# A change to a kernel

A Trainium2 kernel in raw Bass. Each change is traced through the code before it is run; then its result is given, and at the end why.

## The inputs

From the reference program:

~~~python
kernel_name = 'mk_sandwich_d1_jaxref_r8_29bc3e'
~~~

The reference program's inputs, by name, type and shape:

~~~text
L0_attn_hidden_states: float32 [2, 1024, 512]
L0_attn_w_in: float32 [1284, 512]
L0_attn_conv_w: float32 [768, 4]
L0_attn_conv_b: float32 [768]
L0_attn_A_log: float32 [4]
L0_attn_D: float32 [4]
L0_attn_dt_bias: float32 [4]
L0_attn_w_out: float32 [512, 512]
L0_attn_ln1_w: float32 [512]
L0_attn_ln2_w: float32 [512]
L0_attn_gate_w: float32 [1792, 512]
L0_attn_up_w: float32 [1792, 512]
L0_attn_down_w: float32 [512, 1792]
L0_ffn_lora_A: float32 [8, 16, 512]
L0_ffn_lora_B: float32 [8, 512, 16]
L0_ffn_W: float32 [512, 512]
L0_ffn_bias: float32 [512]
L0_ffn_lora_weights: float32 [8]
~~~

## The kernel

This version passes the check below. Parts that the changes do not touch are left out, as marked.

~~~python
from contextlib import ExitStack
import concourse.bass as bass
from concourse import mybir
F32 = mybir.dt.float32
F32R = mybir.dt.float32r
ALU = mybir.AluOpType
ACT = mybir.ActivationFunctionType
P = 128
EPS = 1e-5
BATCH, SEQ, D_MODEL = 2, 1024, 512
HEADS, STATE, TAPS = 4, 128, 4
D_INNER = 512
D_PROJ = 2 * D_INNER + 2 * P + HEADS
# ... lines 14 to 16 left out
KD = D_MODEL // P
TILES = 4
BT = TILES * P
BLOCKS = BATCH * SEQ // BT
CPB = TILES // BATCH
CW = CPB * P
FT = INTER // P
# ... lines 24 to 29 left out
NG = len(IN_GROUPS)
IN_AT = [[9, 10], [0, 1, 2], [3, 4, 5], [6, 7, 8]]
CONV_AT = [[], [1], [2, 3, 4], [5, 6]]
SEED = 2
def is_last(j):
    return isinstance(j, int) and j == BLOCKS
class Signal:
    def __init__(self, nc, ctx, name, per, seeded=True):
        self.sem = ctx.enter_context(nc.semaphore(name))
        self.per = per
        self.base = SEED if seeded else 0
    def at(self, block, n=None):
        return (block + self.base) * self.per + (self.per if n is None else n)
    def seed(self, engine, done=0):
        engine.sem_inc(self.sem, (self.base + done) * self.per)
def waits_apart(engine, passed):
    engine.sem_inc(passed, 1)
def sandwich_program(nc, x, w_in, w_out, conv_w, conv_b, a_log, d_skip, dt_bias, ln1, ln2, gate, up, down,
# ... lines 48 to 58 stand in the diff
        def psum(name):
            return ctx.enter_context(nc.psum_tensor(name, [P, 512], F32))
# ... lines 61 to 67 stand in the diff
        zt_hi, zt_lo = (v[:, 0:KD * BT].rearrange("p (k t) -> p k t", k=KD) for v in turned)
        raw = sb("raw", [P, CONV, BATCH, TAPS - 1 + CW])
        CX = CONV * BT
        cx = sb("cx", [P, 2 * CX])
        ZS = HEADS * BT
        zs = sb("zs", [P, 2 * ZS])
        xr = sb("xr", [P, TILES, D_MODEL])
        xb32 = sb("xb32", [P, 2, P])
        b_hi, b_lo = sb("b_hi", [P, P], F32R), sb("b_lo", [P, P], F32R)
        xb_hi, xb_lo = sb("xb_hi", [P, 2, 2, P], F32R), sb("xb_lo", [P, 2, 2, P], F32R)
        c_hi, c_lo = sb("c_hi", [P, HEADS, P], F32R), sb("c_lo", [P, HEADS, P], F32R)
        r_hi, r_lo = sb("r_hi", [P, HEADS, P], F32R), sb("r_lo", [P, HEADS, P], F32R)
        dec = sb("dec", [P, HEADS, P])
        ecs = sb("ecs", [P, HEADS, P])
        mdt = sb("mdt", [P, HEADS, P])
        att32 = sb("att32", [P, HEADS, P])
        att_hi, att_lo = sb("att_hi", [P, 2, HEADS, P], F32R), sb("att_lo", [P, 2, HEADS, P], F32R)
        cp32 = sb("cp32", [P, HEADS, P])
        cp_hi, cp_lo = sb("cp_hi", [P, 2, HEADS, P], F32R), sb("cp_lo", [P, 2, HEADS, P], F32R)
        xs32 = sb("xs32", [P, HEADS, P])
        xs_hi, xs_lo = sb("xs_hi", [P, HEADS, P], F32R), sb("xs_lo", [P, HEADS, P], F32R)
        state = sb("state", [P, BATCH, HEADS, P])
        s_hi, s_lo = sb("s_hi", [P, 2, HEADS, P], F32R), sb("s_lo", [P, 2, HEADS, P], F32R)
        y32 = sb("y32", [P, HEADS, P])
        y_hi, y_lo = sb("y_hi", [P, HEADS, P], F32R), sb("y_lo", [P, HEADS, P], F32R)
# ... lines 93 to 98 stand in the diff
        mhalf = sb("mhalf", [P, TILES])
        bn = sb("bn", [P, TILES, 6])
        mv = sb("mv", [P, TILES, 2])
        lt = sb("lt", [P, 8, TILES])
        lz = sb("lz", [P, 2, TILES])
        lnk = sb("lnk", [P, BLOCKS * 2 * TILES])
        DH = TILES * HEADS
        dtt = sb("dtt", [P, 8, DH])
        dtv, a_hi, a_lo = sb("dtv", [P, DH]), sb("a_hi", [P, DH], F32R), sb("a_lo", [P, DH])
        wd = sb("wd", [P, HEADS])
        p_in = [psum("p_in0"), psum("p_in1")]
        p_tr, p_d, p_s, p_y, p_st, p_o = (psum(n) for n in ("p_tr", "p_d", "p_s", "p_y", "p_st", "p_o"))
        ln1_in, par_in, wout_in = (sig(n, 1, False) for n in ("ln1_in", "par_in", "wout_in"))
        win_in = [sig(f"win_in{k}", 1, False) for k in range(KD)]
# ... lines 113 to 118 stand in the diff
            sig(n, 1, False) for n in ("zeroed", "win_scaled", "wi_hi_made", "wi_lo_made", "wi_lo_pool", "wo_hi_made",
                                       "wo_lo_made", "neg_a_made"))
        dve = {n: sig(n, per) for n, per in dict(
            bn_made=TILES, mean_var=TILES, normed=TILES, zt_lo_made=TILES, tap=4 * CONV, hist=1,
            dt_abs=1, dt_step=14, dt_tail=4, dt_ready=1, xb_copied=4, xb_lo_made=4, wd_made=4, xs_made=4,
            t1=4, t2=4, att_made=4, s_lo_made=4, s_updated=4, y_gated=4, y_lo_made=4, xhat=4, h_made=4).items()}
        act = {n: sig(n, per) for n, per in dict(
            zt_hi_made=TILES, in_out=NG, silu_made=CONV, dt_exp=1, dec_made=4, ecs_made=4, c_hi_made=4, b_hi_made=4,
            xb_hi_made=4, att_hi_made=4, cp_hi_made=4, xs_hi_made=4, s_hi_made=4, y_hi_made=4).items()}
        pool = {n: sig(n, per) for n, per in dict(
            ln_step=11, ln_scale=1, r_made=4, mdt_made=4, c_lo_made=4, b_lo_made=4, att_lo_made=4, cp_made=4,
            cp_lo_made=4, xs_lo_made=4, s_decayed=4).items()}
        pe = {n: sig(n, per) for n, per in dict(
            zt_ps=TILES, in_ps=NG, dt_turned=1, d_ps=4, cs_ps=4, tr_ps=4, sc_ps=4, y_ps=4, st_ps=4, o_ps=4).items()}
        s = {**dve, **act, **pool, **pe}
        passed_pool, passed_vector = (ctx.enter_context(nc.semaphore(n)) for n in ("passed_pool", "passed_vector"))
        block = ctx.enter_context(nc.Block())
# ... lines 136 to 152 left out
        def _(sp):
            def load_x(i):
                for b in range(BATCH):
                    src = x_blocks[b, bass.ds(i, 1)].rearrange("o p c d -> (o p) c d")
                    sp.dma_start(xin[:, b * CPB:(b + 1) * CPB, :], src).then_inc(x_in.sem, 16)
            def load_xr(i, u):
                src = x_blocks[u // CPB, bass.ds(i, 1)].rearrange("o p c d -> (o p) c d")[:, u % CPB, :]
                sp.dma_start(xr[:, u, :], src).then_inc(xr_in[u].sem, 16)
            def store_h(i, q):
                u = ORDER[q]
                sp.wait_ge(s["h_made"].sem, s["h_made"].at(i, q + 1))
                sp.dma_start(h_scratch[bass.ds(i * TILES + u, 1)].rearrange("o p d -> (o p) d"), xr[:, u, :])\
                    .then_inc(h_out.sem, 16)
            def store_and_load(i, q):
                store_h(i, q)
                sp.wait_ge(h_out.sem, h_out.at(i, 16 * (q + 1)))
                load_xr(i + 1, ORDER[q])
            load_x(0)
            sp.dma_start(ln1_sb[:], ln1).then_inc(ln1_in.sem, 16)
            for k in range(KD):
                sp.dma_start(cx[:, k * D_PROJ:(k + 1) * D_PROJ], w_in[k * P:(k + 1) * P, :]).then_inc(win_in[k].sem, 16)
            sp.dma_start(cw_sb[:], conv_w).then_inc(par_in.sem, 16)
            sp.dma_start(cb_sb[:], conv_b).then_inc(par_in.sem, 16)
            for n, src in enumerate((a_log, d_skip, dt_bias)):
                sp.dma_start(head_sb[:, n, :], src).then_inc(par_in.sem, 16)
            sp.dma_start(zs[:, ZS:ZS + HEADS * D_MODEL].rearrange("p (h n) -> p h n", h=HEADS),
                         w_out.rearrange("(h p) n -> p h n", p=P)).then_inc(wout_in.sem, 16)
            for u in range(TILES):
                load_xr(0, u)
            def body(i, first, more):
                sp.wait_ge(s["zt_ps"].sem, s["zt_ps"].at(i))
                if more:
                    load_x(i + 1)
                else:
                    sp.dma_start(xin[:, :, :], h_scratch[0:TILES].rearrange("u p d -> p u d")).then_inc(x_in.sem, 16)
                if not first:
                    for q in range(1, TILES):
                        store_and_load(i - 1, q)
                if more:
                    store_and_load(i, 0)
                else:
                    store_h(i, 0)
            body(0, True, True)
# ... lines 196 to 201 stand in the diff
        @block.tensor
        def _(t):
            for v in pe.values():
                v.seed(t)
            def turn(j):
                for u in range(TILES):
                    t.wait_ge(s["normed"].sem, s["normed"].at(j, u + 1))
                    if u == 0:
                        t.wait_ge(s["in_out"].sem, s["in_out"].at(j - 1, NG - 1))
                    if u == 1:
                        t.wait_ge(s["xs_made"].sem, s["xs_made"].at(j - 1, 1))
                    if u == 2:
                        t.wait_ge(s["t2"].sem, s["t2"].at(j - 1, 1))
                    if u == 3:
                        t.wait_ge(s["in_out"].sem, s["in_out"].at(j - 1))
                    for k in range(KD):
                        ins = nc.tensor.transpose(turn_banks[u][:, k * P:(k + 1) * P], xin[:, u, k * P:(k + 1) * P],
                                                  ident[:, :])
                    ins.then_inc(s["zt_ps"].sem, 1)
            def project(j, groups):
                for g in groups:
# ... lines 223 to 236 left out
                    else:
                        n = 0
                        for k in range(KD):
                            for l, r in split_passes(wi_hi, wi_lo, zt_hi, zt_lo):
# ... lines 241 to 250 left out
            def front(i, q, back_of=None):
                def scores():
# ... lines 253 to 257 left out
                    for n, (l, r) in enumerate(split_passes(b_hi, b_lo, c_hi, c_lo)):
# ... lines 259 to 277 left out
            def back(i, q):
# ... lines 279 to 281 left out
                for n, (l, r) in enumerate(split_passes(xb_hi, xb_lo, xs_hi, xs_lo)):
# ... lines 283 to 287 left out
                for n, (l, r) in enumerate(split_passes(xb_hi, xb_lo, att_hi, att_lo)):
# ... lines 289 to 294 left out
                for h in range(HEADS):
                    for n, (l, r) in enumerate(split_passes(s_hi, s_lo, cp_hi, cp_lo)):
# ... lines 297 to 359 left out
        def _(a):
            for v in act.values():
                v.seed(a)
            def turn(j):
                for u in range(TILES):
                    a.wait_ge(s["zt_ps"].sem, s["zt_ps"].at(j, u + 1))
                    if u == 0:
                        a.wait_ge(s["in_ps"].sem, s["in_ps"].at(j - 1))
                    nc.scalar.copy(zt_hi[:, :, u * P:(u + 1) * P],
                                   turn_banks[u][:, :].rearrange("p (k t) -> p k t", k=KD)).then_inc(s["zt_hi_made"].sem, 1)
            def evacuate(j, groups):
                for g in groups:
                    kind, _, n = IN_GROUPS[g]
                    a.wait_ge(s["in_ps"].sem, s["in_ps"].at(j, g + 1))
                    if kind == "dt":
                        a.wait_ge(s["y_lo_made"].sem, s["y_lo_made"].at(j - 1, 0))
                        ins = nc.scalar.copy(y32[0:2 * HEADS, :, :].rearrange("p u t -> p (u t)"), p_in[g % 2][0:2 * HEADS, :])
                    elif kind == "conv":
                        a.wait_ge(s["hist"].sem, s["hist"].at(j - 1))
                        ins = nc.scalar.copy(raw[:, n, :, TAPS - 1:], p_in[g % 2][:, :].rearrange("p (b t) -> p b t", b=BATCH))
# ... lines 380 to 389 left out
            def prepare_b(i, q):
                a.wait_ge(s["sc_ps"].sem, s["sc_ps"].at(i, q))
                a.wait_ge(s["xb_copied"].sem, s["xb_copied"].at(i, q + 1))
                nc.scalar.copy(b_hi[:, :], xb32[:, 1, :]).then_inc(s["b_hi_made"].sem, 1)
            def prepare_c(i, q):
                if q == 0:
                    a.wait_ge(s["silu_made"].sem, s["silu_made"].at(i))
                nc.scalar.copy(c_hi[:, :, :], c_of(i, ORDER[q])).then_inc(s["c_hi_made"].sem, 1)
# ... lines 398 to 400 left out
            def front(i, q):
# ... lines 402 to 404 left out
                nc.scalar.copy(flat(s_hi[:, q % 2, :, :]), flat(state[:, b, :, :])).then_inc(s["s_hi_made"].sem, 1)
# ... lines 406 to 409 left out
                nc.scalar.copy(xb_hi[:, q % 2, :, :].rearrange("p n t -> p (n t)"), p_tr[:, 0:2 * P]).then_inc(s["xb_hi_made"].sem, 1)
# ... lines 411 to 413 left out
            def halves(i, q):
                a.wait_ge(s["xs_made"].sem, s["xs_made"].at(i, q + 1))
                a.wait_ge(s["st_ps"].sem, s["st_ps"].at(i, q))
                nc.scalar.copy(flat(xs_hi[:, :, :]), flat(xs32[:, :, :])).then_inc(s["xs_hi_made"].sem, 1)
                a.wait_ge(s["cp_made"].sem, s["cp_made"].at(i, q + 1))
                nc.scalar.copy(flat(cp_hi[:, q % 2, :, :]), flat(cp32[:, :, :])).then_inc(s["cp_hi_made"].sem, 1)
                a.wait_ge(s["att_made"].sem, s["att_made"].at(i, q + 1))
                nc.scalar.copy(flat(att_hi[:, q % 2, :, :]), flat(att32[:, :, :])).then_inc(s["att_hi_made"].sem, 1)
            def back(i, q):
                a.wait_ge(s["y_gated"].sem, s["y_gated"].at(i, q + 1))
                a.wait_ge(s["o_ps"].sem, s["o_ps"].at(i, q))
                nc.scalar.copy(flat(y_hi[:, :, :]), flat(y32[:, :, :])).then_inc(s["y_hi_made"].sem, 1)
# ... lines 426 to 469 left out
            wv = cx[:, 0:KD * D_PROJ].rearrange("p (k n) -> p k n", k=KD)
            def split_w(k):
                a.wait_ge(win_scaled.sem, win_scaled.at(0, k + 1))
                nc.scalar.copy(wi_hi[:, k, :], wv[:, k, 0:NW])
                nc.scalar.copy(wdt[:, k, 0:HEADS], wv[:, k, NW:D_PROJ]).then_inc(wi_hi_made.sem, 1)
# ... lines 475 to 477 left out
            a.wait_ge(par_in.sem, par_in.at(0, 5 * 16))
            nc.scalar.activation(neg_a[:, :], head_sb[:, 0, :], ACT.Exp).then_inc(neg_a_made.sem, 1)
            evacuate(0, IN_AT[1][:1])
            dt_exp(0)
            evacuate(0, IN_AT[1][1:])
            evacuate(0, IN_AT[2])
            a.wait_ge(wout_in.sem, wout_in.at(0, 16))
            nc.scalar.copy(turned[0][:, KD * BT:KD * BT + HEADS * D_MODEL], zs[:, ZS:ZS + HEADS * D_MODEL]).then_inc(wo_hi_made.sem, 1)
            evacuate(0, IN_AT[3])
            activate(0)
            body(0, True, True)
            with nc.scalar.Fori(1, BLOCKS - 1) as i:
                body(i, False, True)
            body(BLOCKS - 1, False, False)
            last = BLOCKS - 1
# ... lines 493 to 498 stand in the diff
            for v in pool.values():
                v.seed(g)
            nc.gpsimd.memset(ident[:, :], 0.0).then_inc(mask_made.sem, 1)
            nc.gpsimd.memset(upper[:, :], 1.0).then_inc(mask_made.sem, 1)
            nc.gpsimd.memset(after_f, 1.0).then_inc(mask_made.sem, 1)
            nc.gpsimd.memset(ones_f, 1.0).then_inc(mask_made.sem, 1)
            nc.gpsimd.memset(mhalf[:, :], -0.5).then_inc(consts.sem, 1)
            g.wait_ge(mask_made.sem, mask_made.at(0, 4))
            nc.gpsimd.affine_select(out=ident[:, :], in_=ident[:, :], compare_op=ALU.not_equal, fill=1.0, base=0,
                                    pattern=[[-1, P]], channel_multiplier=1).then_inc(consts.sem, 1)
            nc.gpsimd.affine_select(out=upper[:, :], in_=upper[:, :], compare_op=ALU.is_ge, fill=0.0, base=0,
                                    pattern=[[1, P]], channel_multiplier=-1).then_inc(consts.sem, 1)
            nc.gpsimd.affine_select(out=after_f, in_=after_f, compare_op=ALU.is_gt, fill=0.0, base=0,
                                    pattern=[[-1, P]], channel_multiplier=1).then_inc(mask_made.sem, 1)
            g.wait_ge(mask_made.sem, mask_made.at(0, 5))
# ... lines 514 to 568 left out
            def prepare(i, q):
# ... lines 570 to 575 left out
                nc.gpsimd.tensor_tensor(b_lo[:, :], xb32[:, 1, :], b_hi[:, :].bitcast(F32), ALU.subtract)\
# ... lines 577 to 579 left out
                nc.gpsimd.tensor_tensor(c_lo[:, :, :], c_of(i, u), c_hi[:, :, :].bitcast(F32), ALU.subtract)\
                    .then_inc(s["c_lo_made"].sem, 1)
            def front(i, q):
# ... lines 583 to 588 left out
                nc.gpsimd.tensor_tensor(flat(xs_lo[:, :, :]), flat(xs32[:, :, :]), flat(xs_hi[:, :, :].bitcast(F32)),
                                        ALU.subtract).then_inc(s["xs_lo_made"].sem, 1)
                g.wait_ge(s["cp_hi_made"].sem, s["cp_hi_made"].at(i, q + 1))
                nc.gpsimd.tensor_tensor(flat(cp_lo[:, q % 2, :, :]), flat(cp32[:, :, :]),
                                        flat(cp_hi[:, q % 2, :, :].bitcast(F32)), ALU.subtract).then_inc(s["cp_lo_made"].sem, 1)
# ... lines 594 to 596 left out
                nc.gpsimd.tensor_tensor(flat(att_lo[:, q % 2, :, :]), flat(att32[:, :, :]),
                                        flat(att_hi[:, q % 2, :, :].bitcast(F32)), ALU.subtract).then_inc(s["att_lo_made"].sem, 1)
# ... lines 599 to 616 left out
            wv = cx[:, 0:KD * D_PROJ].rearrange("p (k n) -> p k n", k=KD)
            for k in range(1, KD, 2):
                g.wait_ge(wi_hi_made.sem, wi_hi_made.at(0, k + 1))
                nc.gpsimd.tensor_tensor(wi_lo[:, k, :], wv[:, k, 0:NW], wi_hi[:, k, :].bitcast(F32), ALU.subtract)\
                    .then_inc(wi_lo_pool.sem, 1)
            g.wait_ge(wo_hi_made.sem, wo_hi_made.at(0, 1))
            nc.gpsimd.tensor_tensor(turned[1][:, KD * BT:KD * BT + HEADS * D_MODEL], zs[:, ZS:ZS + HEADS * D_MODEL], turned[0][:, KD * BT:KD * BT + HEADS * D_MODEL].bitcast(F32),
                                    ALU.subtract).then_inc(wo_lo_made.sem, 1)
# ... lines 625 to 632 left out
        def _(v):
            for e in dve.values():
                e.seed(v)
            def stats(j):
                v.wait_ge(x_in.sem, x_in.at(j, 16) if is_last(j) else x_in.at(j))
                v.wait_ge(s["ln_scale"].sem, s["ln_scale"].at(j - 1))
                for u in range(TILES):
                    nc.vector.bn_stats(bn[:, u, :], xin[:, u, :]).then_inc(s["bn_made"].sem, 1)
# ... lines 641 to 644 left out
            def normalise(j):
                v.wait_ge(s["ln_scale"].sem, s["ln_scale"].at(j))
                for u in range(TILES):
                    if is_last(j):
                        nc.vector.tensor_scalar(xin[:, u, :], xin[:, u, :], lz[:, 0, u:u + 1], None, ALU.mult)\
                            .then_inc(s["normed"].sem, 1)
                        continue
                    nc.vector.tensor_scalar(xin[:, u, :], xin[:, u, :], lz[:, 0, u:u + 1], lz[:, 1, u:u + 1],
                                            ALU.mult, ALU.add).then_inc(s["normed"].sem, 1)
            def turn(j):
                for u in range(TILES):
                    v.wait_ge(s["zt_hi_made"].sem, s["zt_hi_made"].at(j, u + 1))
                    cols = slice(u * P, (u + 1) * P)
                    nc.vector.tensor_tensor(zt_lo[:, :, cols], turn_banks[u][:, :].rearrange("p (k t) -> p k t", k=KD),
                                            zt_hi[:, :, cols].bitcast(F32), ALU.subtract).then_inc(s["zt_lo_made"].sem, 1)
# ... lines 660 to 710 left out
            def dt_write(j):
# ... lines 712 to 725 left out
                nc.vector.tensor_tensor(a_lo[:, :], t4, a_hi[:, :].bitcast(F32), ALU.subtract).then_inc(s["dt_ready"].sem, 1)
# ... lines 727 to 735 left out
            def take_state(i, q):
                v.wait_ge(s["s_hi_made"].sem, s["s_hi_made"].at(i, q + 1))
                nc.vector.tensor_tensor(flat(s_lo[:, q % 2, :, :]), flat(state[:, ORDER[q] // CPB, :, :]),
                                        flat(s_hi[:, q % 2, :, :].bitcast(F32)), ALU.subtract).then_inc(s["s_lo_made"].sem, 1)
            def front(i, q):
                u = ORDER[q]
                v.wait_ge(s["xb_hi_made"].sem, s["xb_hi_made"].at(i, q + 1))
                nc.vector.tensor_tensor(xb_lo[:, q % 2, :, :].rearrange("p n t -> p (n t)"), p_tr[:, 0:2 * P],
                                        xb_hi[:, q % 2, :, :].rearrange("p n t -> p (n t)").bitcast(F32), ALU.subtract)\
# ... lines 745 to 780 left out
            def low_y(i, q):
                v.wait_ge(s["y_hi_made"].sem, s["y_hi_made"].at(i, q + 1))
                nc.vector.tensor_tensor(flat(y_lo[:, :, :]), flat(y32[:, :, :]), flat(y_hi[:, :, :].bitcast(F32)),
                                        ALU.subtract).then_inc(s["y_lo_made"].sem, 1)
# ... lines 785 to 802 left out
            def body(i, first, more):
# ... lines 804 to 823 left out
                take_state(i, 1)
                front(i, 1)
                if more:
                    dt_start(i + 1)
                if more:
                    rest(i, 1, 1 if first else 2)
                prepare(i, 2)
                if not more:
                    rest(i, 1)
                if more:
                    dt_finish(i + 1)
                    convolve(i + 1, CONV_AT[1])
                take_state(i, 2)
                front(i, 2)
                if more:
                    rest(i, 2)
# ... lines 840 to 845 stand in the diff
            nc.vector.memset(state[:, :, :, :], 0.0).then_inc(zeroed.sem, 1)
            stats(0)
            v.wait_ge(ln1_in.sem, ln1_in.at(0, 16))
            wv = cx[:, 0:KD * D_PROJ].rearrange("p (k n) -> p k n", k=KD)
            def scale_w(k):
                v.wait_ge(win_in[k].sem, win_in[k].at(0, 16))
                nc.vector.tensor_scalar(wv[:, k, :], wv[:, k, :], ln1_sb[:, k:k + 1], None, ALU.mult).then_inc(win_scaled.sem, 1)
            def low_w(k):
                v.wait_ge(wi_hi_made.sem, wi_hi_made.at(0, k + 1))
                if k % 2 == 0:
                    nc.vector.tensor_tensor(wi_lo[:, k, :], wv[:, k, 0:NW], wi_hi[:, k, :].bitcast(F32), ALU.subtract)
                nc.vector.tensor_tensor(wdt[:, k, HEADS:], wv[:, k, NW:D_PROJ], wdt[:, k, 0:HEADS].bitcast(F32), ALU.subtract)\
                    .then_inc(wi_lo_made.sem, 1)
            scale_w(0)
            scale_w(1)
            low_w(0)
# ... lines 862 to 869 left out
            dt_start(0)
            v.wait_ge(neg_a_made.sem, neg_a_made.at(0, 1))
            v.wait_ge(zeroed.sem, zeroed.at(0, 2))
            v.wait_ge(wi_lo_made.sem, wi_lo_made.at(0, KD))
            v.wait_ge(wi_lo_pool.sem, wi_lo_pool.at(0, 2))
            dt_finish(0)
            dt_write(0)
            convolve(0, range(1, CONV))
            prepare(0, 0)
            convolve(0, [CONV])
            keep_history(0)
            body(0, True, True)
            with nc.vector.Fori(1, BLOCKS - 1) as i:
                body(i, False, True)
            body(BLOCKS - 1, False, False)
            last = BLOCKS - 1
# ... lines 886 to 896 stand in the diff
        def psum(name):
            return ctx.enter_context(nc.psum_tensor(name, [P, 512], F32))
        def sig(name, per, seeded=True):
            return Signal(nc, ctx, name, per, seeded)
        D = D_MODEL
        PIECE = 2
# ... lines 903 to 910 stand in the diff
        g32, m32 = sb("g32", [P, BT]), sb("m32", [P, BT])
        m_hi, m_lo = sb("m_hi", [P, 2, BT], F32R), sb("m_lo", [P, 2, BT], F32R)
        hr = sb("hr", [P, TILES, D])
        x1 = sb("x1", [P, TILES, D])
# ... lines 915 to 921 stand in the diff
        mhalf = sb("mhalf2", [P, TILES])
        bn = sb("bn2", [P, 4, TILES, 6])
        mv = sb("mv2", [P, 4, TILES, 2])
        tmp = sb("tmp", [P, 4, 4, TILES])
        scl = sb("scl", [P, 4, 2, TILES])
        p_g, p_u, p_x, p_f = (psum(n) for n in ("p_g", "p_u", "p_x", "p_f"))
        p_m = [psum(f"p_m{u}") for u in range(TILES)]
        par_in, lora_in, wt_in = (sig(n, 1, False) for n in ("par2_in", "lora_in", "wt_in"))
        piece_in = [sig(f"piece_in{c}", 1, False) for c in range(PIECES)]
        hz_in = [sig(f"hz_in{n}", 16 * TILES // 2, False) for n in range(2)]
        hr_in, x1_in = sig("hr_in", 16, False), sig("x1_in", 32, False)
        out_done = sig("out_done", 16 * TILES)
        consts, ident_zero = sig("consts2", 1, False), sig("ident_zero", 1, False)
        w_scaled, lora_scaled, lora_ps, lora_added, we_hi_made, we_lo_made = (
            sig(n, 1, False) for n in ("w_scaled", "lora_scaled", "lora_ps", "lora_added", "we_hi_made", "we_lo_made"))
        pe = {n: sig(n, per) for n, per in dict(
            g_ps=FT, u_ps=FT, dn_ps=FT, z2_ps=TILES, z3_ps=TILES, f_ps=TILES).items()}
        act = {n: sig(n, per) for n, per in dict(
            silu_made=FT, m_hi_made=FT, gu_hi_made=FT, dn_hi_made=FT, z2_hi_made=TILES, z3_hi_made=TILES).items()}
        dve = {n: sig(n, per) for n, per in dict(
# ... lines 942 to 945 left out
        pool = {n: sig(n, per) for n, per in dict(
            gu_lo_made=FT, st_h=3 * TILES, sc_h=TILES, st_1=3, sc_1=1, st_2=3, sc_2=1, st_3=3 * TILES, sc_3=TILES,
            x1_made=TILES, out_made=TILES).items()}
        s = {**pe, **act, **dve, **pool}
        last_out = sig("last_out", 1, False)
        TURNED_ALREADY = ("z2_ps", "z2_hi_made", "z2_lo_made", "z2_made", "bn_h", "mv_h", "st_h", "sc_h")
        passed_pool, passed_vector = (ctx.enter_context(nc.semaphore(n)) for n in ("passed_pool", "passed_vector"))
        block = ctx.enter_context(nc.Block())
# ... lines 954 to 959 left out
        end_z3 = [w_gu[:, u, 0, 0:D] for u in range(TILES)]
        end_fo = [w_gu[:, u, 1, 0:D] for u in range(TILES)]
        end_hi = [gu_hi[:, u // 2, :, u % 2, :] for u in range(TILES)]
        end_lo = [gu_lo[:, u // 2, :, u % 2, :] for u in range(TILES)]
# ... lines 964 to 973 left out
        def _(sp):
            def load_tile(j, u):
                sp.wait_ge(s["z2_ps"].sem, s["z2_ps"].at(j, u - 1))
                sp.dma_start(hz[:, u % 2, :], h_scratch[bass.ds(j * TILES + u, 1)].rearrange("o p d -> (o p) d"))\
                    .then_inc(hz_in[u % 2].sem, 16)
            def load_hr(j):
                sp.dma_start(hr[:, :, :], h_scratch[bass.ds(j * TILES, TILES)].rearrange("u p d -> p u d"))\
                    .then_inc(hr_in.sem, 16)
            def load_x1(j):
                for b in range(BATCH):
                    sp.dma_start(x1[:, b * CPB:(b + 1) * CPB, :], x_blocks[b, bass.ds(j, 1)].rearrange("o p c d -> (o p) c d"))\
                        .then_inc(x1_in.sem, 16)
            def store(t, u):
                sp.wait_ge(s["out_made"].sem, s["out_made"].at(t, u + 1))
                sp.dma_start(o_tiles[u // CPB, bass.ds(t, 1), u % CPB].rearrange("o p d -> (o p) d"), fo[:, :])\
                    .then_inc(out_done.sem, 16)
            def load_piece(c):
                cols = slice(c * PIECE * P, (c + 1) * PIECE * P)
                for n, w in enumerate((gate, up)):
                    sp.dma_start(w_gu[:, :, n, cols], w[:, cols].rearrange("(k p) f -> p k f", p=P)).then_inc(piece_in[c].sem, 16)
                sp.dma_start(w_dn[:, c * PIECE:(c + 1) * PIECE, :],
                             down[cols, :].rearrange("(f p) d -> p f d", p=P)).then_inc(piece_in[c].sem, 16)
            out_done.seed(sp)
            sp.dma_start(ln2_sb[:, :], ln2).then_inc(par_in.sem, 16)
            load_piece(0)
            load_piece(1)
            for dst, src in ((z3, lora_a), (fo, lora_b), (coef, lora_coef), (bias, ffn_bias)):
                sp.dma_start(dst[:, :], src).then_inc(lora_in.sem, 16)
            sp.dma_start(x1[:, :, :], w_ffn.rearrange("(k p) o -> p k o", p=P)).then_inc(wt_in.sem, 16)
            for c in range(2, PIECES):
                load_piece(c)
            def body(j, tail, more):
                if tail:
                    sp.wait_ge(s["x1_made"].sem, s["x1_made"].at(j - 1))
# ... lines 1008 to 1010 left out
                for u in range(TILES):
                    if more and u + 1 < TILES:
                        load_tile(j + 1, u + 1)
                    if tail:
                        store(j - 1, u)
                if not tail:
                    sp.wait_ge(we_lo_made.sem, we_lo_made.at(0, 1))
# ... lines 1018 to 1022 left out
            for u in range(TILES):
                if u < TILES - 1:
                    sp.wait_ge(s["out_made"].sem, s["out_made"].at(LAST, u + 1))
                else:
                    sp.wait_ge(last_out.sem, last_out.at(0))
                sp.dma_start(o_tiles[u // CPB, BLOCKS - 1, u % CPB], end_fo[u]).then_inc(out_done.sem, 16)
            sp.wait_ge(out_done.sem, out_done.at(BLOCKS - 1))
        @block.tensor
        def _(t):
# ... lines 1032 to 1047 left out
            def linear(j, u):
# ... lines 1049 to 1051 left out
                for k in range(KD):
                    for l, r in split_passes(z3t_hi, z3t_lo, we_hi, we_lo):
# ... lines 1054 to 1056 left out
            def gate_up(j, f, which):
                n = 0
                bank = (p_g, p_u)[which]
                for k in range(KD):
                    for l, r in split_passes(gu_hi, gu_lo, zt_hi, zt_lo):
# ... lines 1062 to 1065 left out
            def down_part(j, f, last=False):
# ... lines 1067 to 1072 left out
                for u in range(TILES):
                    for n, (l, r) in enumerate(split_passes(m_hi, m_lo, dn_hi, dn_lo)):
# ... lines 1075 to 1080 left out
            def body(j, tail, more):
                t.wait_ge(s["z2_lo_made"].sem, s["z2_lo_made"].at(j))
                for f in range(FT):
                    t.wait_ge(s["gu_hi_made"].sem, s["gu_hi_made"].at(j, f + 1))
                    t.wait_ge(s["gu_lo_made"].sem, s["gu_lo_made"].at(j, f + 1))
# ... lines 1086 to 1091 left out
                    if not tail and f in LORA_AT:
# ... lines 1093 to 1098 left out
                    if tail and f in Z3_AT:
                        turn_z3(j - 1, Z3_AT[f], more)
                    if tail and f in F_AT:
                        linear(j - 1, F_AT[f])
                    if more and f in F_AT:
                        if tail:
# ... lines 1105 to 1118 left out
            def end_product(u):
                t.wait_ge(s["z3_lo_made"].sem, s["z3_lo_made"].at(LAST, u + 1))
                n = 0
                for k in range(KD):
                    for l, r in split_passes(end_hi[u], end_lo[u], we_hi, we_lo):
# ... lines 1124 to 1127 left out
            for u in range(HALF):
                end_turn(u)
            end_product(0)
            for u in range(HALF, TILES):
                end_turn(u)
            for u in range(1, TILES):
                end_product(u)
        @block.scalar
        def _(a):
            for n, v in act.items():
                v.seed(a, n in TURNED_ALREADY)
            def split_gu(j, n, f):
                cols = slice(f * P, (f + 1) * P)
                a.wait_ge(w_scaled.sem, w_scaled.at(0, (f // PIECE + 1) * KD))
                a.wait_ge(s["u_ps"].sem, s["u_ps"].at(j, n))
                for w in range(2):
# ... lines 1144 to 1149 stand in the diff
                a.wait_ge(s["z2_ps"].sem, s["z2_ps"].at(j, u + 1))
                a.wait_ge(s["u_ps"].sem, s["u_ps"].at(j - 2))
                nc.scalar.copy(zt_tile(zt_hi, j, u), p_x[:, :].rearrange("p (k t) -> p k t", k=KD))\
                    .then_inc(s["z2_hi_made"].sem, 1)
            def turn_z3(j, u):
                a.wait_ge(s["z3_ps"].sem, s["z3_ps"].at(j, u + 1))
                a.wait_ge(s["f_ps"].sem, s["f_ps"].at(j, u))
                nc.scalar.copy(z3t_hi[:, :, :].rearrange("p k t -> p (k t)"), p_x[:, :]).then_inc(s["z3_hi_made"].sem, 1)
# ... lines 1158 to 1164 stand in the diff
                    if tail and f - 1 in Z3_AT:
                        turn_z3(j - 1, Z3_AT[f - 1])
                    if more and f - 1 in F_AT:
                        turn_z2(j + 1, F_AT[f - 1])
                    a.wait_ge(s["g_ps"].sem, s["g_ps"].at(j, f + 1))
                    a.wait_ge(s["m_made"].sem, s["m_made"].at(j, f))
                    nc.scalar.activation(g32[:, :], p_g[:, :], ACT.Silu).then_inc(s["silu_made"].sem, 1)
                    a.wait_ge(s["m_made"].sem, s["m_made"].at(j, f + 1))
                    a.wait_ge(s["dn_ps"].sem, s["dn_ps"].at(j, f - 1))
                    nc.scalar.copy(m_hi[:, f % 2, :], m32[:, :]).then_inc(s["m_hi_made"].sem, 1)
# ... lines 1175 to 1181 stand in the diff
            body(BLOCKS - 1, True, False)
            for u in range(TILES):
                a.wait_ge(s["z3_ps"].sem, s["z3_ps"].at(LAST, u + 1))
                nc.scalar.copy(end_hi[u], end_turned[u][:, :].rearrange("p (k t) -> p k t", k=KD))\
                    .then_inc(s["z3_hi_made"].sem, 1)
        H, N1, N2, N3 = range(4)
        @block.gpsimd
        def _(g):
            for n, v in pool.items():
                v.seed(g, n in TURNED_ALREADY)
            nc.gpsimd.memset(mhalf[:, :], -0.5).then_inc(consts.sem, 1)
            nc.gpsimd.memset(ident[:, :], 0.0).then_inc(ident_zero.sem, 1)
            g.wait_ge(ident_zero.sem, ident_zero.at(0, 1))
            nc.gpsimd.affine_select(out=ident[:, :], in_=ident[:, :], compare_op=ALU.not_equal, fill=1.0, base=0,
                                    pattern=[[-1, P]], channel_multiplier=1).then_inc(consts.sem, 1)
            g.wait_ge(consts.sem, consts.at(0, 2))
# ... lines 1198 to 1214 left out
            def split_lo(j, n, f):
                cols = slice(f * P, (f + 1) * P)
                g.wait_ge(s["gu_hi_made"].sem, s["gu_hi_made"].at(j, n))
                for w in range(2):
                    ins = nc.gpsimd.tensor_tensor(gu_lo[:, f % 2, :, w, :], w_gu[:, :, w, cols],
                                                  gu_hi[:, f % 2, :, w, :].bitcast(F32), ALU.subtract)
                ins.then_inc(s["gu_lo_made"].sem, 1)
# ... lines 1222 to 1232 left out
                chain(s["st_3"], s["sc_3"], j, 3 * u, N3, slice(u, u + 1), False)
            def norm_1(j):
                g.wait_ge(s["mv_1"].sem, s["mv_1"].at(j))
                g.wait_ge(s["n1_made"].sem, s["n1_made"].at(j - 1))
                waits_apart(g, passed_pool)
                chain(s["st_1"], s["sc_1"], j, 0, N1, slice(0, TILES), False)
            def first_sum(j):
                g.wait_ge(x1_in.sem, x1_in.at(j))
                for u in range(TILES):
                    g.wait_ge(s["n1_made"].sem, s["n1_made"].at(j, u + 1))
                    nc.gpsimd.tensor_tensor(x1[:, u, :], x1[:, u, :], hr[:, u, :], ALU.add).then_inc(s["x1_made"].sem, 1)
            def norm_2(j):
                g.wait_ge(s["mv_2"].sem, s["mv_2"].at(j))
                g.wait_ge(s["z3_made"].sem, s["z3_made"].at(j - 1))
                waits_apart(g, passed_pool)
                chain(s["st_2"], s["sc_2"], j, 0, N2, slice(0, TILES), False)
# ... lines 1249 to 1255 stand in the diff
                        if f in STORE_AT:
                            end(j - 1, STORE_AT[f])
                        if f == 0:
                            norm_1(j - 1)
                        if f == 1:
                            first_sum(j - 1)
                        if f == 2:
                            norm_2(j - 1)
                        if f in OUT_AT:
# ... lines 1265 to 1271 stand in the diff
            body(BLOCKS - 1, True, False)
            for row, n in ((N1, "1"), (N2, "2")):
                for half in range(2):
                    g.wait_ge(s["mv_" + n].sem, s["mv_" + n].at(LAST, HALF * (half + 1)))
                    waits_apart(g, passed_pool)
                    chain(s["st_" + n], s["sc_" + n], LAST, 3 * half, row, slice(HALF * half, HALF * (half + 1)), False)
            def end_sum(u):
                g.wait_ge(s["n3_made"].sem, s["n3_made"].at(LAST, u + 1))
                nc.gpsimd.tensor_tensor(end_fo[u], end_fo[u], x1[:, u, :], ALU.add).then_inc(s["out_made"].sem, 1)
            for u in range(TILES):
                g.wait_ge(s["mv_3"].sem, s["mv_3"].at(LAST, u + 1))
                waits_apart(g, passed_pool)
                chain(s["st_3"], s["sc_3"], LAST, 3 * u, N3, slice(u, u + 1), False)
                if u < TILES - 1:
                    end_sum(u)
        @block.vector
        def _(v):
# ... lines 1289 to 1297 left out
            def scale_weights(c):
                v.wait_ge(piece_in[c].sem, piece_in[c].at(0, 48))
                v.wait_ge(par_in.sem, par_in.at(0, 16))
                cols = slice(c * PIECE * P, (c + 1) * PIECE * P)
                for k in range(KD):
                    nc.vector.tensor_scalar(w_gu[:, k, :, cols], w_gu[:, k, :, cols], ln2_sb[:, k:k + 1], None, ALU.mult)\
                        .then_inc(w_scaled.sem, 1)
            def split_dn(j, f):
                v.wait_ge(s["dn_hi_made"].sem, s["dn_hi_made"].at(j, f + 1))
                nc.vector.tensor_tensor(dn_lo[:, f % 2, :], w_dn[:, f, :], dn_hi[:, f % 2, :].bitcast(F32), ALU.subtract)\
# ... lines 1308 to 1316 left out
            def turn_z2(j, u):
                v.wait_ge(s["z2_hi_made"].sem, s["z2_hi_made"].at(j, u + 1))
                nc.vector.tensor_tensor(zt_tile(zt_lo, j, u), p_x[:, :].rearrange("p (k t) -> p k t", k=KD),
                                        zt_tile(zt_hi, j, u).bitcast(F32), ALU.subtract).then_inc(s["z2_lo_made"].sem, 1)
# ... lines 1321 to 1343 left out
            def turn_z3(j, u):
                v.wait_ge(s["z3_hi_made"].sem, s["z3_hi_made"].at(j, u + 1))
                nc.vector.tensor_tensor(z3t_lo[:, :, :].rearrange("p k t -> p (k t)"), p_x[:, :],
                                        z3t_hi[:, :, :].rearrange("p k t -> p (k t)").bitcast(F32), ALU.subtract)\
# ... lines 1348 to 1358 left out
            def body(j, tail, more):
                for f in range(FT):
                    split_dn(j, f)
                    if tail:
# ... lines 1363 to 1380 left out
                    nc.vector.tensor_tensor(m_lo[:, f % 2, :], m32[:, :], m_hi[:, f % 2, :].bitcast(F32), ALU.subtract)\
                        .then_inc(s["m_lo_made"].sem, 1)
                    if not tail:
                        if f % PIECE == 0 and f // PIECE + 1 < PIECES:
                            scale_weights(f // PIECE + 1)
# ... lines 1386 to 1390 left out
                        if f == FT - 2:
                            v.wait_ge(we_hi_made.sem, we_hi_made.at(0, 1))
                            nc.vector.tensor_tensor(we_lo[:, :, :], x1[:, :, :], we_hi[:, :, :].bitcast(F32), ALU.subtract)\
                                .then_inc(we_lo_made.sem, 1)
                    if tail:
# ... lines 1396 to 1436 left out
            def end_low(u):
                v.wait_ge(s["z3_hi_made"].sem, s["z3_hi_made"].at(LAST, u + 1))
                nc.vector.tensor_tensor(end_lo[u], end_turned[u][:, :].rearrange("p (k t) -> p k t", k=KD),
                                        end_hi[u].bitcast(F32), ALU.subtract).then_inc(s["z3_lo_made"].sem, 1)
# ... lines 1441 to 1463 left out
def kernel(**inputs):
# ... lines 1465 to 1470 left out
    arrays = {
        "x": a["hidden_states"].reshape(BATCH * SEQ, D_MODEL),
        "w_in": a["w_in"].T,
        "w_out": a["w_out"].T,
        "conv_w": a["conv_w"].reshape(CONV, P, TAPS).transpose(1, 0, 2),
        "conv_b": columns(a["conv_b"], CONV),
        "a_log": every(a["A_log"]), "d_skip": every(a["D"]), "dt_bias": every(a["dt_bias"]),
        "ln1": columns(a["ln1_w"], KD), "ln2": columns(a["ln2_w"], KD),
        "gate": a["gate_w"].T, "up": a["up_w"].T, "down": a["down_w"].T,
        "lora_a": a["ffn_lora_A"].reshape(RANKS, D_MODEL),
        "lora_b": a["ffn_lora_B"].transpose(0, 2, 1).reshape(RANKS, D_MODEL),
        "w_ffn": a["ffn_W"].T,
        "ffn_bias": every(a["ffn_bias"]),
        "lora_coef": np.repeat(a["ffn_lora_weights"], RANKS // a["ffn_lora_weights"].size).reshape(RANKS, 1),
# ... lines 1485 to 1488 left out
    h_scratch = nc.dram_tensor("h_scratch", (BLOCKS * TILES, P, D_MODEL), F32, kind="Internal").ap()
    out = nc.dram_tensor("out", (BATCH, SEQ, D_MODEL), F32, kind="ExternalOutput").ap()
    sandwich_program(nc, h_scratch=h_scratch, out=out.rearrange("b s d -> (b s) d"), **aps)
    r = _run(nc, [arrays], core_ids=[0])
    return r.results[0]["out"]
~~~

## The check

Each version is built for the chip and then run in the instruction-level simulator with its race detector on. The run must end, and the outputs must be finite and agree with the reference within bounds. A version can fail by a data race, a semaphore race, a deadlock, NaN or inf, wrong values, a read of memory that it has not written, or a refusal by the build. The simulator fills memory that was never written with NaN and refuses most reads of bytes that still belong to an earlier tile.

## Change 1, to the kernel above

~~~diff
--- before.py
+++ after.py
@@ -48,11 +48,17 @@
                      lora_a, lora_b, w_ffn, ffn_bias, lora_coef, h_scratch, out):
     with ExitStack() as ctx:
         turned = [ctx.enter_context(nc.sbuf_tensor(n, [P, 2 * KD * BT], F32R)) for n in ("turned_hi", "turned_lo")]
-        state_space_phase(nc, x, w_in, w_out, conv_w, conv_b, a_log, d_skip, dt_bias, ln1, h_scratch, turned)
-        mlp_phase(nc, x, ln2, gate, up, down, lora_a, lora_b, w_ffn, ffn_bias, lora_coef, h_scratch, out, turned)
+        split = [ctx.enter_context(nc.sbuf_tensor(n, [P, KD * (D_PROJ - HEADS)], F32R)) for n in ("split_a", "split_b")]
+        gu = [split[0][:, n * 4 * KD * P:(n + 1) * 4 * KD * P].rearrange("p (f k w c) -> p f k w c", f=2, k=KD, w=2)
+              for n in range(2)]
+        state_space_phase(nc, x, w_in, w_out, conv_w, conv_b, a_log, d_skip, dt_bias, ln1, ln2, gate, up, h_scratch,
+                          turned, split, gu)
+        mlp_phase(nc, x, ln2, gate, up, down, lora_a, lora_b, w_ffn, ffn_bias, lora_coef, h_scratch, out, turned, split,
+                  gu)
 def split_passes(hi_l, lo_l, hi_r, lo_r):
     return [(hi_l, hi_r), (hi_l, lo_r), (lo_l, hi_r)]
-def state_space_phase(nc, x, w_in, w_out, conv_w, conv_b, a_log, d_skip, dt_bias, ln1, h_scratch, turned):
+def state_space_phase(nc, x, w_in, w_out, conv_w, conv_b, a_log, d_skip, dt_bias, ln1, ln2, gate, up,
+                      h_scratch, turned, split, gu):
     with ExitStack() as ctx:
         def sb(name, shape, dt=F32):
             return ctx.enter_context(nc.sbuf_tensor(name, shape, dt))
@@ -61,7 +67,7 @@
         def sig(name, per, seeded=True):
             return Signal(nc, ctx, name, per, seeded)
         NW = D_PROJ - HEADS
-        wi_hi, wi_lo = sb("wi_hi", [P, KD, NW], F32R), sb("wi_lo", [P, KD, NW], F32R)
+        wi_hi, wi_lo = (v[:, :].rearrange("p (k n) -> p k n", k=KD) for v in split)
         wdt = sb("wdt", [P, KD, 2 * HEADS], F32R)
         wo_hi, wo_lo = (v[:, KD * BT:KD * BT + HEADS * D_MODEL].rearrange("p (h n) -> p h n", h=HEADS) for v in turned)
         xin = sb("xin", [P, TILES, D_MODEL])
@@ -93,6 +99,8 @@
         ident, upper = sb("ident", [P, P]), sb("upper", [P, P])
         after_f, ones_f = xb32[:, 0, :], xb32[:, 1, :]
         after, ones = sb("after", [P, P], F32R), sb("ones", [P, P], F32R)
+        first_w = xin[:, :, :].rearrange("p k (w c) -> p k w c", w=2)
+        ln2_first = sb("ln2_first", [P, KD])
         ln1_sb, cw_sb, cb_sb = sb("ln1_sb", [P, KD]), sb("cw_sb", [P, CONV, TAPS]), sb("cb_sb", [P, CONV])
         head_sb = sb("head_sb", [P, 3, HEADS])
         neg_a = sb("neg_a", [P, HEADS])
@@ -113,6 +121,7 @@
         x_in = sig("x_in", 32, False)
         xr_in = [sig(f"xr_in{u}", 16, False) for u in range(TILES)]
         h_out = sig("h_out", 16 * TILES, False)
+        first_w_in, first_w_scaled, first_w_hi = (sig(n, 1, False) for n in ("first_w_in", "first_w_scaled", "first_w_hi"))
         consts = sig("consts", 1, False)
         mask_made = sig("mask_made", 1, False)
         zeroed, win_scaled, wi_hi_made, wi_lo_made, wi_lo_pool, wo_hi_made, wo_lo_made, neg_a_made = (
@@ -196,6 +205,10 @@
             with nc.sync.Fori(1, BLOCKS - 1) as i:
                 body(i, False, True)
             body(BLOCKS - 1, False, False)
+            sp.wait_ge(s["zt_ps"].sem, s["zt_ps"].at(BLOCKS))
+            for n, w in enumerate((gate, up)):
+                sp.dma_start(first_w[:, :, n, :], w[:, 0:2 * P].rearrange("(k p) f -> p k f", p=P)).then_inc(first_w_in.sem, 16)
+            sp.dma_start(ln2_first[:, :], ln2).then_inc(first_w_in.sem, 16)
             for q in range(1, TILES):
                 store_h(BLOCKS - 1, q)
             sp.wait_ge(h_out.sem, h_out.at(BLOCKS - 1))
@@ -493,6 +506,10 @@
             front(last, 3)
             halves(last, 3)
             back(last, 2)
+            a.wait_ge(first_w_scaled.sem, first_w_scaled.at(0, KD))
+            for f in range(2):
+                for w in range(2):
+                    nc.scalar.copy(gu[0][:, f, :, w, :], first_w[:, :, w, f * P:(f + 1) * P]).then_inc(first_w_hi.sem, 1)
             back(last, 3)
         @block.gpsimd
         def _(g):
@@ -840,6 +857,10 @@
                 prepare(i, 3)
                 if not more:
                     rest(i, 2)
+                    v.wait_ge(first_w_in.sem, first_w_in.at(0, 3 * 16))
+                    for k in range(KD):
+                        nc.vector.tensor_scalar(xin[:, k, :], xin[:, k, :], ln2_first[:, k:k + 1], None, ALU.mult)\
+                            .then_inc(first_w_scaled.sem, 1)
                 if more:
                     convolve(i + 1, CONV_AT[2])
             nc.vector.memset(raw[:, :, :, 0:TAPS - 1], 0.0).then_inc(zeroed.sem, 1)
@@ -886,11 +907,16 @@
             take_state(last, 3)
             front(last, 3)
             rest(last, 3)
+            for f in range(2):
+                for w in range(2):
+                    v.wait_ge(first_w_hi.sem, first_w_hi.at(0, 2 * f + w + 1))
+                    nc.vector.tensor_tensor(gu[1][:, f, :, w, :], first_w[:, :, w, f * P:(f + 1) * P],
+                                            gu[0][:, f, :, w, :].bitcast(F32), ALU.subtract)
             back(last, 3)
             output(last, 2)
             low_y(last, 3)
             output(last, 3)
-def mlp_phase(nc, x, ln2, gate, up, down, lora_a, lora_b, w_ffn, ffn_bias, lora_coef, h_scratch, out, turned):
+def mlp_phase(nc, x, ln2, gate, up, down, lora_a, lora_b, w_ffn, ffn_bias, lora_coef, h_scratch, out, turned, split, gu):
     with ExitStack() as ctx:
         def sb(name, shape, dt=F32):
             return ctx.enter_context(nc.sbuf_tensor(name, shape, dt))
@@ -903,8 +929,8 @@
         PIECES = FT // PIECE
         w_gu = sb("w_gu", [P, KD, 2, INTER])
         w_dn = sb("w_dn", [P, FT, D])
-        gu_hi, gu_lo = sb("gu_hi", [P, 2, KD, 2, P], F32R), sb("gu_lo", [P, 2, KD, 2, P], F32R)
-        dn_hi, dn_lo = sb("dn_hi", [P, 2, D], F32R), sb("dn_lo", [P, 2, D], F32R)
+        gu_hi, gu_lo = gu
+        dn_hi, dn_lo = (v[:, 8 * KD * P:8 * KD * P + 2 * D].rearrange("p (f d) -> p f d", f=2) for v in split)
         ZT = KD * BT
         zt_hi, zt_lo = turned
         hz = sb("hz", [P, 2, D])
@@ -915,7 +941,7 @@
         z3 = sb("z3", [P, D])
         z3t_hi, z3t_lo = sb("z3t_hi", [P, KD, P], F32R), sb("z3t_lo", [P, KD, P], F32R)
         fo = sb("fo", [P, D])
-        we_hi, we_lo = sb("we_hi", [P, KD, D], F32R), sb("we_lo", [P, KD, D], F32R)
+        we_hi, we_lo = (split[1][:, n * KD * D:(n + 1) * KD * D].rearrange("p (k d) -> p k d", k=KD) for n in range(2))
         bias = sb("bias", [P, D])
         ident = sb("ident2", [P, P])
         ln2_sb, coef = sb("ln2_sb", [P, KD]), sb("coef", [P, 1])
@@ -1144,6 +1170,7 @@
                     ins = nc.scalar.copy(gu_hi[:, f % 2, :, w, :], w_gu[:, :, w, cols])
                 ins.then_inc(s["gu_hi_made"].sem, 1)
             def split_dn(j, f):
+                a.wait_ge(w_scaled.sem, w_scaled.at(0, (f // PIECE + 1) * KD))
                 a.wait_ge(s["dn_ps"].sem, s["dn_ps"].at(j, f - 1))
                 nc.scalar.copy(dn_hi[:, f % 2, :], w_dn[:, f, :]).then_inc(s["dn_hi_made"].sem, 1)
             def turn_z2(j, u):
@@ -1158,7 +1185,8 @@
             def body(j, tail, more):
                 for f in range(FT):
                     if f < FT - 1:
-                        split_gu(j, f, f + 1)
+                        if f or tail:
+                            split_gu(j, f, f + 1)
                     elif more:
                         split_gu(j, f, 0)
                     split_dn(j, f)
@@ -1175,7 +1203,7 @@
                     if not tail and f == FT - 3:
                         a.wait_ge(lora_added.sem, lora_added.at(0, KD))
                         nc.scalar.copy(we_hi[:, :, :], x1[:, :, :]).then_inc(we_hi_made.sem, 1)
-            split_gu(0, 0, 0)
+            a.sem_inc(s["gu_hi_made"].sem, 2)
             body(0, False, True)
             with nc.scalar.Fori(1, BLOCKS - 1) as j:
                 body(j, True, True)
@@ -1249,7 +1277,8 @@
             def body(j, tail, more):
                 for f in range(FT):
                     if f < FT - 1:
-                        split_lo(j, f + 2, f + 1)
+                        if f or tail:
+                            split_lo(j, f + 2, f + 1)
                     elif more:
                         split_lo(j, FT + 1, 0)
                     if tail:
@@ -1265,7 +1294,7 @@
                             norm_3(j - 1, OUT_AT[f])
                     if more and f in Z3_AT:
                         norm_h(j + 1, Z3_AT[f])
-            split_lo(0, 1, 0)
+            g.sem_inc(s["gu_lo_made"].sem, 2)
             body(0, False, True)
             with nc.gpsimd.Fori(1, BLOCKS - 1) as j:
                 body(j, True, True)
~~~

### Trace

1. Hunks in order.
- Top level: `split_a`, `split_b`, each [P, 5120] F32R, are hoisted, and `gu` gives two views of `split[0]`. Both phases get new arguments.
- `wi_hi, wi_lo` become views of `split`.
- `first_w` is a view of `xin`; `ln2_first` is new.
- Three unseeded semaphores are added: `first_w_in`, `first_w_scaled`, `first_w_hi`.
- SP: a wait on `zt_ps` and three DMAs, before the last three stores.
- Scalar: four copies into `gu[0]` between `back(last, 2)` and `back(last, 3)`.
- Vector: four scalings of `xin` in the last body; four subtractions into `gu[1]` after `rest(last, 3)`.
- Second phase: `gu_hi/lo`, `dn_hi/lo`, `we_hi/lo` become views of `split`.
- Scalar and pool there: the f=0 and f=1 splits of block 0 become `sem_inc(..., 2)`, and `split_dn` gains a `w_scaled` wait.

2. Do the views overlap? KD=4 and D_PROJ=1284, so each half has 4·1280 = 5120 elements. `gu[0]` is `split[0]` 0:2048 and `gu[1]` is 2048:4096 (2·4·2·128 = 2048 each). `dn` is 4096:5120 in both halves (2·512). `we_hi` and `we_lo` are `split[1]` 0:2048 and 2048:4096. They are disjoint and end exactly at 5120.

3. Space. In the second phase 40 KiB leaves (16 for gu, 8 for dn, 16 for we) and 40 KiB enters. The first phase grows only by `ln2_first`, 16 bytes, but it is tight. `turned` 32768 and `split` 40960 make 73728. `wdt` 128, `xin` 8192, `raw` 12432 (with CONV=6), `cx` 24576, `zs` 16384 and `xr` 8192 bring 143632. From `xb32` through `s_hi/s_lo` brings 203024, and `y32`, `y_hi`, `y_lo` 209168. The masks add 2048; the small vectors 200; `mhalf` to `wd` 1152. That totals 212568, and 212584 with the new tensor. The Trainium skill's SBUF page gives about 208 KiB usable, that is 212992 bytes. Rounding each tensor to 32 bytes adds about 120 bytes and still fits. The rounding rule itself is not in the printed lines, so a small doubt stays.

4. Is `xin` free when SP overwrites it? `sp.wait_ge(s["zt_ps"].sem, s["zt_ps"].at(BLOCKS))` is (4+2)·4+4 = 28: seed 8, blocks 0 to 3 give 16, and the turn of block 4 gives 4. Each increment sits on the last transpose of its tile, after `bn_stats` and `normalise`, which feed it through `normed`. So the statistics, normalising and transposes of `xin` have all ended.

5. DMA counts. Three DMAs at 16 give 48, and the vector waits `first_w_in.at(0, 3 * 16)` = 48, the full sum, so no partial value is trusted. `first_w[:, :, n, :]` is [P, 4, 256], and `w[:, 0:2 * P]` rearranged is [P, 4, 256]. `xin[:, k, :]` covers both gate and up for slab k, scaled by `ln2_first[:, k:k + 1]`, the same factor as `scale_weights` uses.

6. Does writing `gu[0]` race with matmuls reading `wi_hi`? IN_AT[0] = [9, 10] suggests groups 9 and 10 of block 3 are still projected in the last body. Scalar itself evacuates each group after `in_ps.at(j, g + 1)`, and `turn` on scalar waits `in_ps.at(j - 1)`, all groups, before it writes `zt_hi`. With j=4 that is every projection of block 3. The last body has `more` False and starts none for block 4 (the call lines are left out). Scalar's later copies therefore follow all reads of `wi_hi`. The vector's writes to `gu[1]` follow `first_w_hi`, hence the same point.

7. Can the new waits deadlock? The chain is vector waits `first_w_in`, SP issues after `store_h(3, 0)` and `zt_ps` = 28. `store_h(3, 0)` needs `output(3, 0)` on vector. The tail prints `rest(last, 3)` and then `output(last, 2)`, `output(last, 3)`, so `rest(3)` most plausibly holds output 1 and `rest(2)` output 0, which lies just before the new wait. The body of `rest` is left out, but SP's own split (q=0 stored in body i, q=1..3 in the next) agrees.

8. Does PE reach the turn of block 4 without what vector does after its wait? Its waits are `normed`, `in_out` of block 3, `xs_made.at(3, 1)` and `t2.at(3, 1)`: only the first tile's marks. In other bodies it must precede the projection that `dt_start(i + 1)` consumes right after `front(i, 1)`. The placement is early; vector has passed `normalise` by then. The call line itself is left out.

9. Scalar waits `first_w_scaled` = 4 after `back(last, 2)`, which needs `y_gated` of the third tile, made by vector later than the scaling. So this wait is already met. Vector waits `first_w_hi` 1, 2, 3, 4 after `rest(last, 3)`; scalar's four copies need nothing from vector beyond that point. `back(last, 3)` on scalar comes after them, needing vector's `back(last, 3)`. No cycle.

10. Legality and values. `gu[0][:, f, :, w, :]` and `first_w[:, :, w, f * P:(f + 1) * P]` are both [P, 4, 128], as in `split_gu` for f=0,1. The subtract reads two SBUF tensors both starting at partition 0, so the Trainium skill's quadrant hazard on VectorE does not arise. Its `xin` data was scaled by the same engine, but `first_w_hi` comes after `first_w_scaled`, so the read-after-write is fenced. `gu[1]` writes carry no increment; the later `h_made` increments are on the same strict-FIFO engine and SP waits for them and the stores before the phase ends.

11. Second phase semaphores. `gu_hi_made` is seeded 2·FT, then +2. PE waits 2FT+1 and 2FT+2 for f=0 and 1. Body 0 then makes f=2..FT-1 (FT-2 increments) and one at FT-1: 2+FT-2+1 = FT+1, equal to the earlier 1+FT. `gu_lo_made` counts the same. The first real write, f=2 into slot 0, is `split_gu(0, 1, 2)`, which waits `u_ps.at(0, 1)`, the end of PE's use of slot 0.

12. Waits lost with the removed splits. Scalar learned of piece 0's arrival through `w_scaled` 4; `split_dn(0, 0)` reads `w_dn` and now waits `w_scaled.at(0, 4)` itself. Those increments follow vector's wait for `piece_in[c]` at 48. For f=1 the split of f=2 already waits 8. For f=2 the new value 8 has passed; f=4 needs 12, scaled by vector at f=2, the same schedule as `split_gu` asks. Pool reads `w_gu` for f=2 only after `gu_hi_made.at(0, 3)`, which covers scaling.

13. Forecast. No fault follows from the printed lines. The riskiest access is scalar's overwrite of `wi_hi` bytes, closed by `a.wait_ge(s["in_ps"].sem, s["in_ps"].at(j - 1))` and its evacuations. Residual doubts are the tight space of the first phase and the unseen placement of `output(last, 0)` and of the last turn. The change is expected to pass.

Verdict before the run: it passes the check (chance of passing: 86 in 100).

### Result

The version passed the check.

## Why change 1 passed

A near version read memory that it had not written, or went out of bounds:

~~~text
RuntimeError: Attempt to read data for sbuf tensor w_dn (id: 65) accessed memory that's potentially conflicting with
  - zs (line 64, 
~~~

From that version to this one:

~~~diff
--- before.py
+++ after.py
@@ -1171,4 +1171,5 @@
                 ins.then_inc(s["gu_hi_made"].sem, 1)
             def split_dn(j, f):
+                a.wait_ge(w_scaled.sem, w_scaled.at(0, (f // PIECE + 1) * KD))
                 a.wait_ge(s["dn_ps"].sem, s["dn_ps"].at(j, f - 1))
                 nc.scalar.copy(dn_hi[:, f % 2, :], w_dn[:, f, :]).then_inc(s["dn_hi_made"].sem, 1)
~~~

The easiest break was the first read of `w_dn`. Before the change, scalar ran `split_gu(0, 0, 0)` first; its `w_scaled` wait at 4 also covered `down`. Vector raises `w_scaled` only after `piece_in[c].at(0, 48)`, the full count of three DMAs at 16 (gate, up, down). The change replaces that call with `a.sem_inc(s["gu_hi_made"].sem, 2)` and skips `split_gu` at f=0 of block 0, so `split_dn(0, 0)`, always the first reader of `w_dn`, becomes scalar's first read of any loaded weight, with no `w_scaled` wait before it. Its other wait, `dn_ps.at(0, -1)`, is 2·FT−1, a value the seed meets (PE's seeding line is left out).

The near version lacks only the added `w_scaled` line, and its message names a read of `w_dn` over bytes of the first phase's `zs`. The reader is likely the scalar copy at f=0: at f=1, `split_gu(0, 1, 2)` has already waited for 8. With the line, f=0 and f=1 wait for 4 and f=2 for 8.

The deciding rule comes from code and message: a read must come after the load has written the bytes, which here scalar learns through `w_scaled`, raised after the load's full completion count. The Trainium skill's DMA page agrees that only the full count means landed. On a chip the near version could split stale bytes; not run.

The trace in hindsight. Step 12 decided it: it lists the wait lost with the removed split and gives 4, 8 and 12, which recount correctly. Steps 2, 3, 4 and 11 also recount: 5120 elements, 212584 bytes, 28, and FT+1. Step 9's "made by vector later than the scaling" rests on left-out lines, as the place of `back(last, 2)` on vector is not printed; the absence of a cycle does not need it. Steps 6, 7 and 8 rest partly on unseen calls. The pass settles, for the simulator, the space doubt, the place of the last turn and `output(last, 0)`. Step 10's order for `gu[1]` rests on FIFO order; the pass settles nothing for the chip.

To carry over. When a change removes a prologue step from an engine, list the waits that went with it, and check that the next reader on that engine still waits for the full load count of every tensor they covered, including tensors the removed step never read.
